# A change to a kernel

A Trainium2 kernel in raw Bass. Each change is traced through the code before it is run; then its result is given, and at the end why.

## The reference

~~~python
import numpy as np
import jax
import jax.numpy as jnp
def _softmax(x, axis=-1):
    return jax.nn.softmax(x, axis=axis)
def _gelu(x):
    return jax.nn.gelu(x, approximate=True)
def _silu(x):
    return jax.nn.silu(x)
def _sigmoid(x):
    return jax.nn.sigmoid(x)
def _layernorm(x, axis=-1, eps=1e-05):
    m = jnp.mean(x, axis=axis, keepdims=True)
    v = jnp.var(x, axis=axis, keepdims=True)
    return (x - m) / jnp.sqrt(v + eps)
def _scatter_add(tgt, idx, src, axis=0):
    return tgt.at[idx].add(src)
def _segment_sum(src, seg, n):
    return jax.ops.segment_sum(src, seg, n)
kernel_name = 'mk_seq_preln_d1_jaxref_r8_d7b363'
def setup_inputs(seed: int=0):
    np.random.seed(seed)
    _w = jnp.asarray
    def _L0_attn_setup():
        import jax, jax.numpy as jnp
        import numpy as np
        NUM_HEADS = 16
        DIM = 128
        key = jax.random.key(seed)
        kx, kwq, kbq, kwk, kbk = jax.random.split(key, 5)
        B, N, C = (2, 256, DIM)
        s = 1.0 / np.sqrt(C)
        return {'x': jax.random.normal(kx, (B, N, C), dtype=jnp.float32), 'Wq': jax.random.normal(kwq, (C, C), dtype=jnp.float32) * s, 'bq': jax.random.normal(kbq, (C,), dtype=jnp.float32) * 0.01, 'Wk': jax.random.normal(kwk, (C, C), dtype=jnp.float32) * s, 'bk': jax.random.normal(kbk, (C,), dtype=jnp.float32) * 0.01}
    _L0_attn_in = _L0_attn_setup()
    def _L0_ffn_setup():
        import jax, jax.numpy as jnp
        import numpy as np
        D_MODEL = 128
        N_EXPERTS = 8
        TOP_K = 2
        FFN_HIDDEN = 4 * D_MODEL
        key = jax.random.key(seed)
        ks = jax.random.split(key, 6)
        def xavier(k, shape):
            fan_in, fan_out = (shape[-2], shape[-1])
            lim = jnp.sqrt(6.0 / (fan_in + fan_out))
            return jax.random.uniform(k, shape, jnp.float32, -lim, lim)
        x = jax.random.normal(ks[0], (4, 256, D_MODEL), jnp.float32)
        w_gate = xavier(ks[1], (N_EXPERTS, D_MODEL))
        W1 = xavier(ks[2], (N_EXPERTS, D_MODEL, FFN_HIDDEN))
        b1 = jnp.zeros((N_EXPERTS, FFN_HIDDEN), jnp.float32)
        W2 = xavier(ks[3], (N_EXPERTS, FFN_HIDDEN, D_MODEL))
        b2 = jnp.zeros((N_EXPERTS, D_MODEL), jnp.float32)
        return {'x': x, 'w_gate': w_gate, 'W1': W1, 'b1': b1, 'W2': W2, 'b2': b2}
    _L0_ffn_in = _L0_ffn_setup()
    _d = {'L0_attn_x': _L0_attn_in['x'], 'L0_attn_Wq': _L0_attn_in['Wq'], 'L0_attn_bq': _L0_attn_in['bq'], 'L0_attn_Wk': _L0_attn_in['Wk'], 'L0_attn_bk': _L0_attn_in['bk'], 'L0_ffn_w_gate': _L0_ffn_in['w_gate'], 'L0_ffn_W1': _L0_ffn_in['W1'], 'L0_ffn_b1': _L0_ffn_in['b1'], 'L0_ffn_W2': _L0_ffn_in['W2'], 'L0_ffn_b2': _L0_ffn_in['b2']}
    _x0 = _d['L0_attn_x']
    _d['L0_attn_x'] = jax.random.normal(jax.random.fold_in(jax.random.key(seed), 1), (4, 512, 128), dtype=_x0.dtype)
    del _x0
    return _d
def reference(L0_attn_x, L0_attn_Wq, L0_attn_bq, L0_attn_Wk, L0_attn_bk, L0_ffn_w_gate, L0_ffn_W1, L0_ffn_b1, L0_ffn_W2, L0_ffn_b2):
    def _L0_attn_ref(x, Wq, bq, Wk, bk):
        import jax, jax.numpy as jnp
        import numpy as np
        NUM_HEADS = 16
        DIM = 128
        B, N, C = x.shape
        H = NUM_HEADS
        Dh = C // H
        q = (x @ Wq + bq).reshape(B, N, H, Dh).transpose(0, 2, 1, 3)
        k = (x @ Wk + bk).reshape(B, N, H, Dh).transpose(0, 2, 1, 3)
        v = k
        scale = C ** (-0.5)
        attn = jnp.einsum('bhnd,bhmd->bhnm', q, k) * scale
        attn = jax.nn.softmax(attn, axis=-1)
        out = jnp.einsum('bhnm,bhmd->bhnd', attn, v)
        return out.transpose(0, 2, 1, 3).reshape(B, N, C)
    def _L0_ffn_ref(x, w_gate, W1, b1, W2, b2):
        import jax, jax.numpy as jnp
        import numpy as np
        D_MODEL = 128
        N_EXPERTS = 8
        TOP_K = 2
        FFN_HIDDEN = 4 * D_MODEL
        B, S, D = x.shape
        flat_x = x.reshape(-1, D)
        gate = jax.nn.softmax(flat_x @ w_gate.T, axis=-1)
        topk_scores, topk_idx = jax.lax.top_k(gate, TOP_K)
        cw = (jax.nn.one_hot(topk_idx, N_EXPERTS, dtype=flat_x.dtype) * topk_scores[..., None]).sum(axis=1)
        h = jax.nn.gelu(jnp.einsum('td,edh->teh', flat_x, W1) + b1, approximate=False)
        y = jnp.einsum('teh,ehd->ted', h, W2) + b2
        out = jnp.einsum('ted,te->td', y, cw)
        return out.reshape(B, S, D)
    x = L0_attn_x
    x = x + _L0_attn_ref(_layernorm(x, axis=-1), L0_attn_Wq, L0_attn_bq, L0_attn_Wk, L0_attn_bk)
    x = x + _L0_ffn_ref(_layernorm(x, axis=-1), L0_ffn_w_gate, L0_ffn_W1, L0_ffn_b1, L0_ffn_W2, L0_ffn_b2)
    return x
_drawn_inputs = setup_inputs
def setup_inputs(seed=0):
    import zlib
    import numpy as np
    out = dict(_drawn_inputs(seed))
    spreads = {'L0_ffn_b1': (0.0, 0.1), 'L0_ffn_b2': (0.0, 0.1)}
    factors = {'L0_attn_bq': 37.686, 'L0_attn_bk': 3.684}
    for name, (base, spread) in spreads.items():
        noise = np.random.default_rng([zlib.crc32(name.encode()), seed]).standard_normal(out[name].shape)
        drawn = base * np.exp(spread * noise) if base else spread * noise
        out[name] = jnp.asarray(drawn.astype(out[name].dtype))
    for name, factor in factors.items():
        out[name] = (out[name] * factor).astype(out[name].dtype)
    return out
~~~

## The kernel

This version passes the check below. Parts that the changes do not touch are left out, as marked.

~~~python
from contextlib import ExitStack
import numpy as np
import concourse.bass as bass
from concourse import mybir
ALU = mybir.AluOpType
ACT = mybir.ActivationFunctionType
AX = mybir.AxisListType
F32 = mybir.dt.float32
F16 = mybir.dt.float16
U32 = mybir.dt.uint32
I32 = mybir.dt.int32
P = 128
WSCALE = 64.0
EPS = 1e-5
def preln_attention_moe(nc, x, wq, bq, wk, bk, w_gate, W1, b1, W2, b2, out):
    B, N, C = x.shape
    H, Dh = 16, C // 16
    E, _, F = W1.shape
    T = N // P
    G = H // 4
    HC = F // P
    NB = 23
    SLOTS_F = NB * P
    NQ = 6
    NF = B // 2
# ... lines 26 to 33 stand in the diff
        def sb(name, shape, dt):
            return ctx.enter_context(nc.sbuf_tensor(name, shape, dt))
        def psum(name, shape, dt):
            return ctx.enter_context(nc.psum_tensor(name, shape, dt))
        def sem(name):
            return ctx.enter_context(nc.semaphore(name))
        xs = [nc.dram_tensor(f"xs{f}", [SLOTS_F, 2 * ROW], F16, kind="Internal").ap() for f in range(NF)]
        yt = [nc.dram_tensor(f"yt{f}", [TOKS + SLOTS_F, C], F32, kind="Internal").ap() for f in range(NF)]
        ident = sb("ident", [P, P], F32)
        ident16 = sb("ident16", [P, P], F16)
        iota8 = sb("iota8", [P, E], F32)
# ... lines 45 to 51 stand in the diff
        wqk = sb("wqk", [P, 2 * C], F32)
        bqk = sb("bqk", [P, 2 * C], F32)
        cols = sb("cols", [P, E], F32)
        w1 = sb("w1", [P, E, F], F32)
        w2 = sb("w2", [P, E, F], F32)
        wpk = sb("wpk", [P, E, WB], F16)
# ... lines 58 to 65 stand in the diff
        ve = sb("ve", [P, 2, T], F32)
        rstd = sb("rstd", [P, 2, T], F32)
        minus = sb("minus", [P, 2, T], F32)
# ... lines 69 to 72 left out
        q_aug = sb("q_aug", [P, 2, T, H, 32], F16)
        k_aug = sb("k_aug", [P, T, H, 32], F16)
        v_aug = sb("v_aug", [P, 2, T, H, 32], F32)
        qT0 = sb("qT0", [P, 2, G, N], F16)
        qT1 = sb("qT1", [P, 2, N], F16)
        kT = sb("kT", [P, G, N], F16)
# ... lines 79 to 83 left out
        x1 = sb("x1", [P, B, T, C], F32)
# ... lines 85 to 94 left out
        wgt = sb("wgt", [P, B, T, 2], F32)
# ... lines 96 to 107 left out
        pos = sb("pos", [P, B, 2, T], U32)
# ... lines 109 to 114 left out
        upto = sb("upto", [P, NB, 2, E], F32)
        exp_s = sb("exp_s", [P, 2, NB], F32)
        exp_f = sb("exp_f", [P, NF, NB], F32)
# ... lines 118 to 124 stand in the diff
        iota8i = grid_i[:, 0:E]
        thr_i = grid_i[:, E:5 * E].rearrange("p (e k) -> p e k", k=4)
# ... lines 127 to 136 stand in the diff
        AV = psum("AV", [P, N], F32)
        MISC = psum("MISC", [P, N], F32)
        MISC16 = MISC[:, :].bitcast(F16)
        SM16 = [s[:, :].bitcast(F16) for s in SM]
        ST16 = [ST[:, 1, i, :].bitcast(F16) for i in range(2)]
        UP = [ST[:, 0, i, :] for i in range(2)]
        Y = [ST[:, 1, i, :] for i in range(2)]
        s_const = sem("s_const")
        s_w = sem("s_w")
        s_rows = sem("s_rows")
        s_wf = [sem("s_w1"), sem("s_w2")]
        s_bst = sem("s_bst")
# ... lines 149 to 151 left out
        s_wz = sem("s_wz")
        s_wfs = sem("s_wfs")
        s_wh = sem("s_wh")
        s_wl = sem("s_wl")
        s_b16 = sem("s_b16")
        s_bh = sem("s_bh")
        s_bl = sem("s_bl")
# ... lines 159 to 162 left out
        misc_full = sem("misc_full")
        misc_free = sem("misc_free")
# ... lines 165 to 187 left out
        chosen_done = sem("chosen_done")
        pos_done = sem("pos_done")
        ex_done = sem("ex_done")
# ... lines 191 to 200 stand in the diff
        y_sent = [[sem(f"y_sent{f}{r}") for r in range(3)] for f in range(NF)]
        yg_in = [sem(f"yg_in{b}") for b in range(B)]
        res_done = sem("res_done")
        out_dma = sem("out_dma")
        dve_chain = sem("dve_chain")
# ... lines 206 to 212 stand in the diff
        W_SLOTS = (0, 1, 2, 7, 8, 9, 12, 13)
        def blocks_after(b):
            return range(NF * NB) if b == B - 1 else range(0)
        def steps(b):
            return NF * NB + LAG if b == B - 1 else 0
        def ring_sent(gq):
            return 16 * sum(group_len(k) for k in range(gq % 3, gq + 1, 3) if k // NQ == gq // NQ)
        def group_of(v):
            return NQ * (v // NB) + v % NB // 4
        def group_len(gq):
            return 4 if gq % NQ < NQ - 1 else NB - 4 * (NQ - 1)
        def group_first(gq):
            return NB * (gq // NQ) + 4 * (gq % NQ)
# ... lines 226 to 231 left out
        for b in range(1, B):
# ... lines 233 to 237 left out
            else:
                IN_SLOT[b].update({15: ("xg", 0)})
        def qr_of_slot(b, s):
            if s in QR:
                return ("qr", b, QR.index(s))
            if b < B - 1 and s == 4 * G - 1:
                return ("qr", b + 1, 0)
            return None
        def misc_of_slot(b, s):
            job, qr = IN_SLOT[b].get(s), qr_of_slot(b, s)
# ... lines 248 to 254 stand in the diff
                    jobs = jobs + [("xg", gq + 1)]
            return jobs
        misc_order = [("rows",), ("qr", 0, 0)]
# ... lines 258 to 262 left out
        misc_no = {job: n for n, job in enumerate(misc_order)}
# ... lines 264 to 274 left out
        def _(sp):
            sp.dma_start(xt[:, 0, :, :], x[0].rearrange("(t p) c -> p t c", p=P)).then_inc(x_in[0], 16)
            sp.dma_start(wqk[:, 0:C], wq).then_inc(s_w, 16)
            sp.dma_start(wqk[:, C:2 * C], wk).then_inc(s_w, 16)
# ... lines 279 to 285 stand in the diff
                         W2.rearrange("e (c p) d -> p e c d", p=P)).then_inc(s_wf[1], 16)
            def spread_k(b, n):
                if b <= 1:
                    sp.wait_ge(s_kTm, b + 1)
                else:
                    sp.wait_ge(exp_done, PAIRS * (b - 1))
                    sp.wait_ge(sm_max, SM_N * (b - 1))
                if b == 0:
                    sp.wait_ge(kT_done, n + 1)
                else:
                    sp.wait_ge(misc_free, misc_no["k", b, n] + 1)
                gs = slice(2 * n, 2 * n + 2)
                for j in range(4):
                    sp.dma_start(kTm[32 * j:32 * j + 32, b % 2, gs, j, :], kT[32 * j:32 * j + 32, gs, :]).then_inc(km_in[n], 16)
# ... lines 300 to 321 stand in the diff
                f = b // 2
                for r in range(3):
                    sp.wait_ge(y_sent[f][r], ring_sent(NQ * f + 3 + r))
                rows_b = slice(2 * N * (b % 2), 2 * N * (b % 2) + 2 * N)
                sp.dma_start(yg[:, b, :, :, :], yt[f][rows_b, :].rearrange("(t p r) c -> p t r c", p=P, r=2)).then_inc(yg_in[b], 16)
            def store_out(b):
                sp.wait_ge(res_done, b + 1)
                sp.dma_start(out[b].rearrange("(t p) c -> p t c", p=P), x1[:, b, :, :]).then_inc(out_dma, 16)
# ... lines 330 to 337 stand in the diff
                    js = slice(j0, min(j0 + 8, NB))
                    sp.dma_start(xs[f].rearrange("(j p) c -> p j c", p=P)[:, js, :], xg[:, 0:js.stop - j0, :]).then_inc(s_fill, 16)
            for b in range(B):
                if b == 1:
                    sp.wait_ge(x1_done, G)
                    sp.dma_start(xt[:, 0, :, :], x[3].rearrange("(t p) c -> p t c", p=P)).then_inc(x_in[3], 16)
# ... lines 344 to 348 left out
            for v in range(RW):
                fetch_weights(v)
            for v in blocks_after(B - 1):
# ... lines 352 to 358 stand in the diff
                        load_results(b)
                if v == NB + 20:
                    for b in (0, 1):
# ... lines 362 to 366 left out
            sp.wait_ge(out_dma, 16 * B)
        @block.gpsimd
        def _(pool):
            chain = [0]
            def link(ins):
                chain[0] += 1
                ins.then_inc(pool_chain, 1)
                pool.wait_ge(pool_chain, chain[0])
            def inv_sqrt(b, ln):
# ... lines 376 to 382 left out
                pool.tensor_tensor(shift[:, ln, :], minus[:, ln, :], rstd[:, ln, :], ALU.mult).then_inc(ln_rstd[ln], 1)
            def add_out(b, g):
                pool.wait_ge(misc_free, misc_no["out", b, g] + 1)
                cols_g = slice(32 * g, 32 * g + 32)
                pool.tensor_tensor(x1[:, b, :, cols_g], xt[:, b % 3, :, cols_g], att[:, :, cols_g], ALU.add).then_inc(x1_done, 1)
            link(pool.memset(ident[:, :], 0.0))
            pool.memset(neg_half[:, :], -0.5).then_inc(s_const, 1)
            pool.affine_select(out=ident[:, :], in_=ident[:, :], compare_op=ALU.not_equal, fill=1.0,
                               base=0, pattern=[[-1, P]], channel_multiplier=1).then_inc(s_const, 1)
            pool.wait_ge(s_const, 2)
            pool.tensor_copy(ident16[:, :], ident[:, :]).then_inc(s_const, 1)
# ... lines 394 to 397 left out
            pool.memset(v_aug[:, :, :, :, :].rearrange("p a t h r -> p (a t h) r")[:, :, 8:9], 1.0).then_inc(s_aug_v, 1)
            pool.iota(iota8i[:, :], pattern=[[1, E]], base=0, channel_multiplier=0)
            pool.iota(thr_i[:, :, :], pattern=[[0, E], [P, 4]], base=0, channel_multiplier=0)
# ... lines 401 to 417 stand in the diff
            pool.memset(xg32[:, :, C:C + 1], float(8 * TOKS)).then_inc(s_zero, 1)
            pool.memset(kTm[:, 1, :, :, :], 0.0).then_inc(s_kTm, 1)
            def lo_part(b, n):
                pool.wait_ge(aug_hi, 5 * b + 2 * n + 1)
                qb = q_aug[:, b % 2, :, :, :]
                dst, hi, c0 = [(k_aug[:, :, :, 16:24], k_aug[:, :, :, 0:8], C), (qb[:, :, :, 8:16], qb[:, :, :, 0:8], 0)][n]
                pool.tensor_tensor(dst, qkf[:, :, c0:c0 + C].rearrange("p t (h d) -> p t h d", d=Dh), hi,
                                   ALU.subtract).then_inc(aug_lo, 1)
            def rest_w1(i):
# ... lines 427 to 439 stand in the diff
            def scatter(b, k):
                r, t = k % 2, k // 2
                if k == 0:
# ... lines 443 to 446 left out
                pool.indirect_dma_start(out=xs[b // 2], out_offset=bass.IndirectOffsetOnAxis(ap=pos[:, b, r, t:t + 1], axis=0),
                                        in_=x2s[:, t, :], in_offset=None,
                                        bounds_check=SLOTS_F - 1).then_inc(scat, 16)
            def send_results(gq):
                f, q = gq // NQ, gq % NQ
                pool.wait_ge(yev_done, gq + 1)
                pool.wait_ge(dest_done, gq + 1)
# ... lines 454 to 495 left out
        def _(act):
            qv = qkf[:, :, 0:C].rearrange("p t (h d) -> p t h d", d=Dh)
            kv = qkf[:, :, C:2 * C].rearrange("p t (h d) -> p t h d", d=Dh)
            def hi_part(b, n):
                if b == 0:
                    act.wait_ge(qk_done, 2)
                else:
                    act.wait_ge(misc_free, misc_no["pr", b, 1] + 1)
# ... lines 504 to 508 left out
                dst, src = [(k_aug[:, :, :, 0:8], kv), (k_aug[:, :, :, 8:16], kv), (qb[:, :, :, 0:8], qv),
                            (qb[:, :, :, 16:24], qv), (vb[:, :, :, 0:8], kv)][n]
                act.activation(dst, src, ACT.Copy).then_inc(aug_hi, 1)
            def first_kT(n):
                act.wait_ge(kT_full, n + 1)
                act.activation(kT[:, 2 * n:2 * n + 2, :].rearrange("p g n -> p (g n)"), SM16[n],
                               ACT.Copy).then_inc(kT_done, 1)
            def take_kT(b, n):
                act.wait_ge(misc_full, misc_no["k", b, n] + 1)
                act.wait_ge(km_in[n], 64 * b)
                act.activation(kT[:, 2 * n:2 * n + 2, :].rearrange("p g n -> p (g n)"), MISC16,
                               ACT.Copy).then_inc(misc_free, 1)
            def take_xT(b):
                act.wait_ge(misc_full, misc_no["x", b] + 1)
                act.activation(xT[:, :], MISC[:, :], ACT.Copy).then_inc(misc_free, 1)
            def take_qT(b, n):
                act.wait_ge(misc_full, misc_no["q", b, n] + 1)
                act.activation(qT0[:, b % 2, 2 * n:2 * n + 2, :].rearrange("p g n -> p (g n)"), MISC16,
                               ACT.Copy).then_inc(misc_free, 1)
            def ln_apply(b, ln):
# ... lines 529 to 532 left out
                src = x1[:, b, :, :] if ln else xt[:, b % 3, :, :]
                for t in range(T):
                    act.activation(xn[:, ln, t, :], src[:, t, :], ACT.Identity, scale=rstd[:, ln, t:t + 1],
                                   bias=shift[:, ln, t:t + 1]).then_inc(ln_done[ln], 1)
            def take_qr(b, g):
                act.wait_ge(misc_full, misc_no["qr", b, g] + 1)
                act.activation(qT1[:, g % 2, :], MISC16[:, 0:N], ACT.Copy).then_inc(misc_free, 1)
            for n in range(4):
                hi_part(0, n)
            for n in range(2):
# ... lines 543 to 549 stand in the diff
                n = group_len(gq)
# ... lines 551 to 560 stand in the diff
                    act.wait_ge(y_sent[(gq - 3) // NQ][gq % 3], ring_sent(gq - 3))
                n = group_len(gq)
                act.activation(ysb[:, gq % 3, 0:n, :].rearrange("p j c -> p (j c)"), Y[gq % 2][:, 0:P * n],
                               ACT.Copy).then_inc(yev_done, 1)
# ... lines 565 to 567 left out
            def take_x2(b):
                act.wait_ge(misc_full, misc_no["x2", b] + 1)
                act.activation(x2f[:, :], MISC[:, :], ACT.Copy).then_inc(misc_free, 1)
# ... lines 571 to 573 left out
                act.activation(x2s[:, :, 0:C], xn[:, 1, :, :], ACT.Copy).then_inc(x2hi_done, 1)
            def take_logits(b):
                act.wait_ge(misc_full, misc_no["lg", b] + 1)
                if b >= 1:
                    act.wait_ge(chosen_done, b)
                act.activation(lgs[:, :, :].rearrange("p t e -> p (t e)"), MISC[:, 0:T * E], ACT.Copy).then_inc(misc_free, 1)
            def take_ranks(b):
                act.wait_ge(misc_full, misc_no["rk", b] + 1)
                if b >= 1:
                    act.wait_ge(pos_done, b)
                act.activation(ranks[:, :], MISC[:, 64:136], ACT.Copy).then_inc(misc_free, 1)
            def split_w1(e):
                act.wait_ge(s_wf[0], 16)
                act.activation(w1[:, e, :], w1[:, e, :], ACT.Copy, scale=WSCALE).then_inc(s_wfs, 1)
# ... lines 588 to 609 stand in the diff
                if job[0] == "q":
                    take_qT(job[1], job[2])
                if job[0] == "k":
# ... lines 613 to 615 left out
                if job[0] == "xg":
                    take_xg(job[1])
                if job[0] == "x2":
                    take_x2(job[1])
                if job[0] == "lg":
                    take_logits(job[1])
                if job[0] == "rk":
                    take_ranks(job[1])
            def take_av(gg):
                act.wait_ge(av_step, 4 * (gg + 1))
                act.activation(avs[:, gg % 2, :], AV[:, :], ACT.Copy).then_inc(av_done, 1)
            def weights(b, s, pr):
# ... lines 628 to 631 left out
                act.activation(probs[:, n % 4, :, :], ST[:, n % 2, :, :], ACT.Exp, scale=SCALE).then_inc(exp_done, 1)
            for b in range(B):
                todo = blocks_after(b)
                for s in slots(b):
# ... lines 636 to 648 left out
                        ln_apply(b - 1, 1)
                    if b == 0 and s in W_SLOTS:
# ... lines 651 to 658 stand in the diff
                        take_av(G * b + s // 4 - 1)
                for i in range(steps(b)):
                    for v in todo[i:i + 1]:
# ... lines 662 to 670 stand in the diff
                            take_y(group_of(v))
                for v in todo[steps(b) - LAG - 1:] if b else []:
                    if v + 1 == group_first(group_of(v)) + group_len(group_of(v)):
                        take_y(group_of(v))
        @block.vector
        def _(dve):
            chain = [0]
            def link(ins):
                chain[0] += 1
                ins.then_inc(dve_chain, 1)
                dve.wait_ge(dve_chain, chain[0])
# ... lines 682 to 685 left out
            def ln_aggregate(ln):
# ... lines 687 to 690 left out
                dve.tensor_scalar(ve[:, ln, :], mv[:, ln, :, 1], EPS, None, ALU.add).then_inc(ln_ve[ln], 1)
            def first_apply():
                dve.wait_ge(ln_rstd[0], 1)
                for t in range(T):
                    dve.tensor_scalar(xn[:, 0, t, :], xt[:, 0, t, :], mv[:, 0, t, 0:1], rstd[:, 0, t:t + 1],
                                      ALU.subtract, ALU.mult).then_inc(ln_done[0], 1)
            def first_add_bias(n):
                dve.wait_ge(qk_full, n + 1)
                dve.tensor_tensor(qkf[:, 2 * n:2 * n + 2, :], SM[n][:, :].rearrange("p (t c) -> p t c", t=2),
                                  bqk[:, :].unsqueeze(1).broadcast_to([P, 2, 2 * C]), ALU.add).then_inc(qk_done, 1)
            def add_bias(b, n):
                dve.wait_ge(misc_full, misc_no["pr", b, n] + 1)
                dve.wait_ge(aug_hi, 5 * b)
                dve.wait_ge(aug_lo, 2 * b)
                dve.tensor_tensor(qkf[:, 2 * n:2 * n + 2, :], MISC[:, :].rearrange("p (t c) -> p t c", t=2),
                                  bqk[:, :].unsqueeze(1).broadcast_to([P, 2, 2 * C]), ALU.add).then_inc(misc_free, 1)
            def first_lo_part(n):
                dve.wait_ge(aug_hi, 2 * n + 1)
                qb = q_aug[:, 0, :, :, :]
                dst, hi, c0 = [(k_aug[:, :, :, 16:24], k_aug[:, :, :, 0:8], C), (qb[:, :, :, 8:16], qb[:, :, :, 0:8], 0)][n]
                dve.tensor_tensor(dst, qkf[:, :, c0:c0 + C].rearrange("p t (h d) -> p t h d", d=Dh), hi,
                                  ALU.subtract).then_inc(aug_lo, 1)
# ... lines 713 to 727 left out
            def take_out(b, g):
                dve.wait_ge(misc_full, misc_no["out", b, g] + 1)
# ... lines 730 to 732 left out
                dve.tensor_tensor(att[:, :, cols_g].rearrange("p t (j d) -> p t j d", d=Dh),
                                  ot[:, :, :, 0:8],
                                  rden[:, g % 2, :, :].unsqueeze(3).broadcast_to([P, T, 4, Dh]),
                                  ALU.mult).then_inc(misc_free, 1)
            def per_tile(a, n):
                return a.unsqueeze(2).broadcast_to([P, T, n])
            def top_values(b):
                dve.wait_ge(misc_free, misc_no["lg", b] + 1)
# ... lines 741 to 751 left out
            def choose(b):
# ... lines 753 to 759 left out
                dve.tensor_tensor(lsh[:, :, :], top[:, :, :], per_tile(top[:, :, 0], E), ALU.subtract).then_inc(lg_shift, 1)
# ... lines 761 to 763 left out
            def count_new(b):
                dve.wait_ge(misc_free, misc_no["rk", b] + 1)
# ... lines 766 to 798 left out
            def place(b):
# ... lines 800 to 802 left out
                link(dve.tensor_reduce(pos_f[:, :, :], pos_p[:, :, :, :], AX.X, ALU.add))
                dve.tensor_copy(pos[:, b, :, :], pos_f[:, :, :]).then_inc(pos_done, 1)
            def compare_ends():
                for h in range(2):
                    last = dve.tensor_tensor(upto[:, :, h, :], ends[:, h, :].unsqueeze(1).broadcast_to([P, NB, E]),
                                             blk[:, :, :], ALU.is_le)
                link(last)
            def name_blocks(f):
                link(dve.tensor_reduce(exp_s[:, 0, :], upto[:, :, :, :].rearrange("p j h e -> p j (h e)"), AX.X, ALU.add))
                link(dve.tensor_scalar(exp_s[:, 1, :], exp_s[:, 0, :], float(E), float(E), ALU.is_ge, ALU.mult))
                link(dve.tensor_tensor(exp_s[:, 0, :], exp_s[:, 0, :], exp_s[:, 1, :], ALU.subtract))
                link(dve.tensor_scalar(exp_f[:, f, :], exp_s[:, 0, :], float(E - 1), None, ALU.min))
# ... lines 815 to 822 stand in the diff
            def gate_weights(b):
                dve.wait_ge(gexp_done, b + 1)
                link(dve.tensor_reduce(gsum[:, :], gexp[:, :, :], AX.X, ALU.add))
# ... lines 826 to 841 stand in the diff
                if job[0] == "out":
                    take_out(job[1], job[2])
# ... lines 844 to 846 left out
            def second_stats(b):
                dve.wait_ge(x1_done, G * (b + 1))
                ln_stats(1, x1[:, b, :, :])
# ... lines 850 to 892 left out
            dve.memset(q_aug[:, 0, :, :, :].rearrange("p t h r -> p (t h r)").bitcast(U32), 0).then_inc(s_aug0, 1)
            dve.memset(k_aug[:, :, :, :].rearrange("p t h r -> p (t h r)").bitcast(U32), 0).then_inc(s_aug0, 1)
# ... lines 895 to 908 left out
            for b in range(B):
                todo = blocks_after(b)
                for s in slots(b):
# ... lines 912 to 922 left out
                    if b == 0 and s == 3:
                        dve.memset(q_aug[:, 1, :, :, :].rearrange("p t h r -> p (t h r)").bitcast(U32), 0).then_inc(s_aug0, 1)
# ... lines 925 to 962 stand in the diff
                for t in range(T):
                    pe.wait_ge(ln_done[0], T * b + t + 1)
                    last = pe.transpose(dst[:, P * t:P * t + P], xn[:, 0, t, :], ident[:, :])
                return last
            def project(t, dst):
                return pe.matmul(dst[:, 256 * (t % 2):256 * (t % 2) + 256], xT[:, P * t:P * t + P], wqk[:, :],
                                 start=True, stop=True)
            def turn_k(b, n, dst):
                pe.wait_ge(aug_hi, 5 * b + 2)
                pe.wait_ge(aug_lo, 2 * b + 1)
                for g in (2 * n, 2 * n + 1):
                    for t in range(T):
                        last = pe.transpose(dst[:, N * (g % 2) + P * t:N * (g % 2) + P * t + P],
# ... lines 976 to 985 left out
            def score_max(b, m):
# ... lines 987 to 990 left out
                if b >= 1 and m % 32 == 0:
                    pe.wait_ge(misc_free, misc_no["q", b, m // 32] + 1)
# ... lines 993 to 1015 left out
            def score_pair(b, s, pr):
# ... lines 1017 to 1020 left out
                if c == 0:
                    pe.wait_ge(misc_free, misc_no["qr", b, g] + 1)
# ... lines 1023 to 1036 left out
            def turn_out(b, g):
                pe.wait_ge(av_done, G * b + g + 1)
                for t in range(T):
# ... lines 1040 to 1050 stand in the diff
                    pe.wait_ge(ln_done[1], T * b + t + 1)
                    last = pe.transpose(MISC[:, P * t:P * t + P], xn[:, 1, t, :], ident[:, :])
                return last
            def logits(b):
                pe.wait_ge(misc_free, misc_no["x2", b] + 1)
                for t in range(T):
                    last = pe.matmul(MISC[:, E * t:E * t + E], x2f[:, P * t:P * t + P], cols[:, :], start=True, stop=True)
                return last
            expert = {}
            def pick_expert(v):
                f, j = v // NB, v % NB
# ... lines 1062 to 1064 left out
            def up(v):
                gq, j = group_of(v), v % NB % 4
                pe.wait_ge(w_in[v % RW], 16 * (v // RW + 1))
# ... lines 1068 to 1079 stand in the diff
                last.then_inc(up_full, 1)
            def down(v):
                gq, j = group_of(v), v % NB % 4
                if v == 0:
                    pe.wait_ge(s_wf[1], 16)
                if j == 0 and gq >= 2:
                    pe.wait_ge(yev_done, gq - 1)
                dst = Y[gq % 2][:, P * j:P * j + P]
                pe.matmul(dst, two[:, :], b2p[:, bass.ds(expert[v], 1), :].rearrange("p a n -> p (a n)"),
                          start=True, stop=False)
                pe.wait_ge(gelu_done, v + 1)
                for c in range(HC):
                    last = pe.matmul(dst, hf[:, v % HR, P * c:P * c + P],
                                     w2[:, bass.ds(expert[v], 1), P * c:P * c + P].rearrange("p a n -> p (a n)"),
                                     start=False, stop=(c == HC - 1))
# ... lines 1095 to 1104 left out
            def fill_misc(job):
                pe.wait_ge(misc_free, misc_no[job])
                if job[0] == "x":
                    last = turn_x(job[1], MISC)
                if job[0] == "pr":
                    pe.wait_ge(misc_free, misc_no["x", job[1]] + 1)
# ... lines 1111 to 1128 left out
                last.then_inc(misc_full, 1)
            pe.wait_ge(s_const, 3)
            pe.wait_ge(s_aug0, 1)
            for _ in range(WARM):
                pe.matmul(AV[:, :], ident16[:, :], q_aug[:, 0, 0, :, :].rearrange("p h r -> p (h r)"), start=True, stop=True)
# ... lines 1134 to 1137 left out
                project(2 * n, SM[n])
                project(2 * n + 1, SM[n]).then_inc(qk_full, 1)
            for n in range(2):
# ... lines 1141 to 1148 stand in the diff
            for b in range(B):
                for s in slots(b):
# ... lines 1151 to 1170 left out
                todo = blocks_after(b)
# ... lines 1172 to 1198 left out
~~~

## The check

Each version is built for the chip and then run in the instruction-level simulator with its race detector on. The run must end, and the outputs must be finite and agree with the reference within bounds. A version can fail by a data race, a semaphore race, a deadlock, NaN or inf, wrong values, a read of memory that it has not written, or a refusal by the build. The simulator fills memory that was never written with NaN and refuses most reads of bytes that still belong to an earlier tile.

## Change 1, to the kernel above

~~~diff
--- before.py
+++ after.py
@@ -26,8 +26,10 @@
     ROW = C + 2
     TOKS = 2 * N * 2
     RW = 6
-    WB = 2 * F + P
+    WB = 2 * F + 2 * HC
     HR = 3
+    XR = 3
+    NROW = E + E * HC
     SCALE = float(C) ** -0.5
     assert C == P and Dh == 8 and N == 512
     with ExitStack() as ctx:
@@ -45,7 +47,6 @@
         neg_half = sb("neg_half", [P, T], F32)
         tri = sb("tri", [P, P], F16)
         ones = sb("ones", [P, P], F16)
-        sel = sb("sel", [P, HC, P], F16)
         two = sb("two", [P, P], F16)
         thr = sb("thr", [P, E, 4], F32)
         blk = sb("blk", [P, NB, E], F32)
@@ -58,8 +59,8 @@
         b2p = sb("b2p", [P, E, P], F16)
         wblk = sb("wblk", [P, RW, WB], F16)
         wblk_flat = wblk[:, :, :].rearrange("p r w -> p (r w)")
-        bst = wblk_flat[0:36, 0:4 * E * P].bitcast(F32).rearrange("p (n e h) -> p n e h", n=2, e=E)
-        bst16 = wblk_flat[0:36, 4 * E * P:6 * E * P].rearrange("p (n e h) -> p n e h", n=2, e=E)
+        bst = wblk_flat[0:33, 0:2 * E * P].bitcast(F32).rearrange("p (e h) -> p e h", e=E)
+        bst16 = wblk_flat[0:33, 2 * E * P:3 * E * P].rearrange("p (e h) -> p e h", e=E)
         xt = sb("xt", [P, 3, T, C], F32)
         stats = sb("stats", [P, 2, T, 6], F32)
         mv = sb("mv", [P, 2, T, 2], F32)
@@ -118,7 +119,7 @@
         exp_i = sb("exp_i", [P, NF, NB + 1], I32)
         same = sb("same", [P, NF, NB], F32)
         dest = sb("dest", [P, NF, NB], U32)
-        xg32 = sb("xg", [P, 8, ROW], F32)
+        xg32 = sb("xg", [P, 4 * XR, ROW], F32)
         xg = xg32[:, :, :].bitcast(F16)
         xgT = sb("xgT", [P, 2, 4, 2, P], F16)
         grid_i = xgT[:, :, :, :, :].rearrange("p q j a n -> p (q j a n)").bitcast(I32)
@@ -127,10 +128,12 @@
         blk_i = grid_i[:, 5 * E:5 * E + NB * E].rearrange("p (j e) -> p j e", e=E)
         spare_i = grid_i[:, 5 * E + NB * E:5 * E + NB * E + NB]
         dest_i = grid_i[:, 480:480 + T]
-        rows = grid_i[0:E, 512:512 + P].bitcast(F32)
+        rows = grid_i[0:NROW, 512:512 + P].bitcast(F32)
         w1_flat = w1[:, :, :].rearrange("p e h -> p (e h)")
         hf = w1_flat[:, 0:HR * F].rearrange("p (r h) -> p r h", r=HR)
         ysb = w1_flat[:, HR * F:(HR + 3) * F].rearrange("p (q j c) -> p q j c", q=3, c=C)
+        hb = w1_flat[:, (HR + 3) * F:(HR + 5) * F].rearrange("p (r h) -> p r h", r=2)
+        b1_all = wpk[:, :, 2 * F:WB].bitcast(F32)
         yg = probs[:, :, :, :].rearrange("p a i n -> p (a i n)").rearrange("p (b t r c) -> p b t r c", b=B, t=T, r=2)
         SM = [psum(f"SM{i}", [P, N], F32) for i in range(2)]
         ST = psum("ST", [P, 2, 2, N], F32)
@@ -191,10 +194,11 @@
         lg_shift = sem("lg_shift")
         gexp_done = sem("gexp_done")
         scat = sem("scat")
-        xg_in = [sem("xg_in0"), sem("xg_in1")]
+        xg_in = [sem(f"xg_in{r}") for r in range(XR)]
         dest_done = sem("dest_done")
         w_in = [sem(f"w_in{i}") for i in range(RW)]
         up_full = sem("up_full")
+        b1_done = sem("b1_done")
         gelu_done = sem("gelu_done")
         down_done = sem("down_done")
         yev_done = sem("yev_done")
@@ -206,7 +210,7 @@
         pool_chain = sem("pool_chain")
         SM_N = 4 * H
         PAIRS = G * 4 * 2
-        LAG = 1
+        LAG = 2
         LEAD = 16
         QR = [-1, 3, 7, 11]
         WARM = 9
@@ -248,7 +252,7 @@
             return [j for j in (job, qr) if j is not None]
         def misc_of_step(b, i):
             todo = blocks_after(b)
-            jobs = {0: [("out", b, 3)], 2: [("x2", b)], 3: [("lg", b)], 4: [("rk", b)]}.get(i, [])
+            jobs = {0: [("out", b, 3)], 3: [("x2", b)], 4: [("lg", b)], 6: [("rk", b)]}.get(i, [])
             for v in todo[i:i + 1]:
                 gq = group_of(v)
                 if v == group_first(gq) + 1 and v - 1 + group_len(gq) in todo:
@@ -279,7 +283,8 @@
             sp.dma_start(bqk[:, 0:C], bq.partition_broadcast(P)).then_inc(s_w, 16)
             sp.dma_start(bqk[:, C:2 * C], bk.partition_broadcast(P)).then_inc(s_w, 16)
             sp.dma_start(w1[:, :, :], W1.rearrange("e d h -> d e h")).then_inc(s_wf[0], 16)
-            sp.dma_start(rows[:, :], w_gate).then_inc(s_rows, 16)
+            sp.dma_start(rows[0:E, :], w_gate).then_inc(s_rows, 16)
+            sp.dma_start(rows[E:NROW, :], b1.rearrange("e (c h) -> (e c) h", h=P)).then_inc(s_rows, 16)
             for b in (1, 2):
                 sp.dma_start(xt[:, b, :, :], x[b].rearrange("(t p) c -> p t c", p=P)).then_inc(x_in[b], 16)
             sp.dma_start(w2[:, :, :].rearrange("p e (c d) -> p e c d", c=HC),
@@ -300,22 +305,22 @@
             def load_slots(gq):
                 f, q = gq // NQ, gq % NQ
                 sp.wait_ge(scat, 16 * 8 * 2 * (f + 1))
-                if gq >= 2:
-                    sp.wait_ge(misc_full, misc_no["xg", gq - 2] + 1)
-                    sp.wait_ge(dest_done, gq - 1)
+                if gq >= XR:
+                    sp.wait_ge(misc_full, misc_no["xg", gq - XR] + 1)
+                    sp.wait_ge(dest_done, gq - XR + 1)
                 js = slice(4 * q, 4 * q + group_len(gq))
-                sp.dma_start(xg[:, 4 * (gq % 2):4 * (gq % 2) + group_len(gq), :],
-                             xs[f].rearrange("(j p) c -> p j c", p=P)[:, js, :]).then_inc(xg_in[gq % 2], 16)
+                sp.dma_start(xg[:, 4 * (gq % XR):4 * (gq % XR) + group_len(gq), :],
+                             xs[f].rearrange("(j p) c -> p j c", p=P)[:, js, :]).then_inc(xg_in[gq % XR], 16)
             def fetch_weights(v):
                 f, j = v // NB, v % NB
                 if v == 0:
                     sp.wait_ge(s_wl, E)
-                    sp.wait_ge(s_bl, 2)
+                    sp.wait_ge(s_bl, 1)
                     sp.wait_ge(s_bh, 2)
                 if j == 0:
                     sp.wait_ge(ex_done, f + 1)
                 if v >= RW:
-                    sp.wait_ge(up_full, v - RW + 1)
+                    sp.wait_ge(b1_done, v - RW + 1)
                 e = sp.value_load(exp_i[0:1, f, j:j + 1], min_val=0, max_val=E - 1)
                 sp.dma_start(wblk[:, v % RW, :], wpk[:, bass.ds(e, 1), :].rearrange("p a w -> p (a w)")).then_inc(w_in[v % RW], 16)
             def load_results(b):
@@ -330,8 +335,7 @@
             for n in range(2):
                 spread_k(0, n)
             for r0 in (0, 32):
-                sp.dma_start(bst[r0:r0 + HC, 0, :, :], b1.rearrange("e (c h) -> c e h", h=P)).then_inc(s_bst, 16)
-                sp.dma_start(bst[r0:r0 + 1, 1, :, :], b2.unsqueeze(0)).then_inc(s_bst, 16)
+                sp.dma_start(bst[r0:r0 + 1, :, :], b2.unsqueeze(0)).then_inc(s_bst, 16)
             sp.wait_ge(s_zero, 1)
             for f in range(NF):
                 for j0 in range(0, NB, 8):
@@ -352,7 +356,7 @@
                 if v + RW in blocks_after(B - 1):
                     fetch_weights(v + RW)
                 gq = group_of(v)
-                if v == group_first(gq) + 2 and gq + 2 < NF * NQ:
+                if v == group_first(gq) and gq + 2 < NF * NQ:
                     load_slots(gq + 2)
                 if v == NB + 10:
                     for b in (0, 1):
@@ -401,17 +405,13 @@
             pool.iota(spare_i[:, :], pattern=[[P, NB]], base=TOKS, channel_multiplier=1)
             pool.iota(dest_i[:, :], pattern=[[2 * P, T]], base=1, channel_multiplier=2)
             pool.iota(blk_i[:, :, :], pattern=[[1, NB], [0, E]], base=0, channel_multiplier=0).then_inc(s_grid, 1)
-            pool.memset(wpk[:, :, 2 * F:WB], 0.0).then_inc(s_wz, 1)
             pool.memset(b2p[:, :, :], 0.0).then_inc(s_wz, 1)
             pool.memset(ones[:, :], 1.0)
             pool.memset(tri[:, :], 1.0)
-            pool.memset(sel[:, :, :], 0.0)
             link(pool.memset(two[:, :], 0.0))
             pool.affine_select(out=tri[:, :], in_=tri[:, :], compare_op=ALU.is_gt, fill=0.0,
                                base=0, pattern=[[1, P]], channel_multiplier=-1)
             for r0 in (0, 32):
-                pool.affine_select(out=sel[:, :, :], in_=sel[:, :, :], compare_op=ALU.not_equal, fill=1.0,
-                                   base=-r0, pattern=[[-1, HC], [0, P]], channel_multiplier=1)
                 link(pool.affine_select(out=two[:, :], in_=two[:, :], compare_op=ALU.not_equal, fill=1.0 / WSCALE,
                                         base=-r0, pattern=[[0, P]], channel_multiplier=1))
             link(pool.memset(xg32[:, :, :], 0.0))
@@ -427,13 +427,11 @@
                 pool.wait_ge(s_wh, i + 1)
                 pool.tensor_tensor(wpk[:, i, F:2 * F], w1[:, i, :], wpk[:, i, 0:F], ALU.subtract).then_inc(s_wl, 1)
             def rest_bias():
-                pool.wait_ge(s_b16, 2)
+                pool.wait_ge(s_b16, 1)
                 pool.wait_ge(s_wl, E)
                 pool.wait_ge(x2lo_done, 1)
-                pool.tensor_tensor(wpk[32:32 + HC, :, 2 * F:WB], bst[32:32 + HC, 0, :, :],
-                                   bst16[32:32 + HC, 0, :, :], ALU.subtract).then_inc(s_bl, 1)
-                pool.tensor_tensor(b2p[32:33, :, :], bst[32:33, 1, :, :], bst16[32:33, 1, :, :], ALU.subtract).then_inc(s_bl, 1)
-                pool.wait_ge(s_bl, 2)
+                pool.tensor_tensor(b2p[32:33, :, :], bst[32:33, :, :], bst16[32:33, :, :], ALU.subtract).then_inc(s_bl, 1)
+                pool.wait_ge(s_bl, 1)
             def rest_x2(b):
                 pool.wait_ge(x2hi_done, b + 1)
                 pool.tensor_tensor(x2s[:, :, C:2 * C], xn[:, 1, :, :], x2s[:, :, 0:C], ALU.subtract).then_inc(x2lo_done, 1)
@@ -543,7 +541,8 @@
                 first_kT(n)
             hi_part(0, 4)
             act.wait_ge(misc_full, misc_no["rows",] + 1)
-            act.activation(cols[:, :], MISC[:, 0:E], ACT.Copy).then_inc(misc_free, 1)
+            act.activation(cols[:, :], MISC[:, 0:E], ACT.Copy).then_inc(s_bh, 1)
+            act.activation(b1_all, MISC[:, E:NROW].rearrange("p (e c) -> p e c", c=HC), ACT.Copy, scale=WSCALE).then_inc(misc_free, 1)
             take_qr(0, 0)
             def take_xg(gq):
                 act.wait_ge(misc_full, misc_no["xg", gq] + 1)
@@ -551,10 +550,10 @@
                 act.activation(xgT[:, gq % 2, 0:n, :, :].rearrange("p j a n -> p (j a n)"), MISC16[:, 0:2 * P * n],
                                ACT.Copy).then_inc(misc_free, 1)
             def gelu(v):
-                act.wait_ge(up_full, v + 1)
+                act.wait_ge(b1_done, v + 1)
                 if v >= HR:
                     act.wait_ge(down_done, v - HR + 1)
-                act.activation(hf[:, v % HR, :], UP[v % 2], ACT.Gelu, scale=1.0 / WSCALE).then_inc(gelu_done, 1)
+                act.activation(hf[:, v % HR, :], hb[:, v % 2, :], ACT.Gelu, scale=1.0 / WSCALE).then_inc(gelu_done, 1)
             def take_y(gq):
                 act.wait_ge(down_done, group_first(gq) + group_len(gq))
                 if gq >= 3:
@@ -588,22 +587,15 @@
                 act.wait_ge(s_wfs, e + 1)
                 act.activation(wpk[:, e, 0:F], w1[:, e, :], ACT.Copy).then_inc(s_wh, 1)
             def split_bias(k):
-                b1_32, b2_32 = slice(32, 32 + HC), slice(32, 33)
                 if k == 0:
-                    act.wait_ge(s_bst, 64)
-                    act.wait_ge(s_wz, 2)
-                    act.activation(bst[b1_32, 0, :, :], bst[b1_32, 0, :, :], ACT.Copy, scale=WSCALE).then_inc(s_wfs, 1)
+                    act.wait_ge(s_bst, 32)
+                    act.wait_ge(s_wz, 1)
+                    act.activation(bst[32:33, :, :], bst[32:33, :, :], ACT.Copy, scale=WSCALE).then_inc(s_wfs, 1)
                 if k == 1:
-                    act.activation(bst[b2_32, 1, :, :], bst[b2_32, 1, :, :], ACT.Copy, scale=WSCALE).then_inc(s_wfs, 1)
+                    act.wait_ge(s_wfs, E + 1)
+                    act.activation(bst16[32:33, :, :], bst[32:33, :, :], ACT.Copy).then_inc(s_b16, 1)
                 if k == 2:
-                    act.wait_ge(s_wfs, E + 2)
-                    act.activation(bst16[b1_32, 0, :, :], bst[b1_32, 0, :, :], ACT.Copy).then_inc(s_b16, 1)
-                if k == 3:
-                    act.activation(bst16[b2_32, 1, :, :], bst[b2_32, 1, :, :], ACT.Copy).then_inc(s_b16, 1)
-                if k == 4:
-                    act.activation(wpk[0:HC, :, 2 * F:WB], bst[0:HC, 0, :, :], ACT.Copy, scale=WSCALE).then_inc(s_bh, 1)
-                if k == 5:
-                    act.activation(b2p[0:1, :, :], bst[0:1, 1, :, :], ACT.Copy, scale=WSCALE).then_inc(s_bh, 1)
+                    act.activation(b2p[0:1, :, :], bst[0:1, :, :], ACT.Copy, scale=WSCALE).then_inc(s_bh, 1)
             def empty_misc(job):
                 if job[0] == "x":
                     take_xT(job[1])
@@ -651,8 +643,8 @@
                         split_w1(W_SLOTS.index(s))
                     if b == 0 and s >= 14:
                         split_bias(s - 14)
-                    if b == 1 and s in (0, 1, 2, 4):
-                        split_bias((0, 1, 2, 4).index(s) + 2)
+                    if b == 1 and s == 0:
+                        split_bias(2)
                     if b >= 1 and s == 11:
                         gate_exp(b - 1)
                     if s % 4 == 0 and G * b + s // 4 >= 1:
@@ -662,9 +654,9 @@
                         gelu(v)
                     for job in misc_of_step(b, i):
                         empty_misc(job)
-                    if i == 1:
+                    if i == 2:
                         ln_apply(b, 1)
-                    if i == 5:
+                    if i == 6:
                         gate_exp(b)
                     for v in todo[i - LAG - 1:i - LAG] if i > LAG else []:
                         if v + 1 == group_first(group_of(v)) + group_len(group_of(v)):
@@ -815,8 +807,8 @@
                 dve.tensor_copy(exp_i[:, f, 0:NB], exp_f[:, f, :]).then_inc(ex_done, 1)
             def name_rows(gq):
                 f, q, n = gq // NQ, gq % NQ, group_len(gq)
-                js, ring = slice(4 * q, 4 * q + n), slice(4 * (gq % 2), 4 * (gq % 2) + n)
-                dve.wait_ge(xg_in[gq % 2], 16 * (gq // 2 + 1))
+                js, ring = slice(4 * q, 4 * q + n), slice(4 * (gq % XR), 4 * (gq % XR) + n)
+                dve.wait_ge(xg_in[gq % XR], 16 * (gq // XR + 1))
                 link(dve.tensor_tensor(same[:, f, js], xg32[:, ring, C + 1], exp_f[:, f, js], ALU.is_equal))
                 link(dve.tensor_tensor(same[:, f, js], xg32[:, ring, C], same[:, f, js], ALU.subtract))
                 dve.tensor_tensor(dest[:, f, js], same[:, f, js], spare[:, js], ALU.min).then_inc(dest_done, 1)
@@ -826,16 +818,24 @@
                 link(dve.reciprocal(grec[:, :], gsum[:, :]))
                 link(dve.scalar_tensor_tensor(out=wgt[:, b, :, :], in0=gexp[:, :, 0:2], scalar=1.0,
                                               in1=per_tile(grec[:, :], 2), op0=ALU.mult, op1=ALU.mult))
-            def finish(b):
-                dve.wait_ge(yg_in[b], 16)
+            def add_b1(v):
+                dve.wait_ge(up_full, v + 1)
+                if v >= 2:
+                    dve.wait_ge(gelu_done, v - 1)
+                dve.tensor_tensor(hb[:, v % 2, :].rearrange("p (c n) -> p c n", c=HC),
+                                  UP[v % 2].rearrange("p (c n) -> p c n", c=HC),
+                                  wblk[:, v % RW, 2 * F:WB].bitcast(F32).unsqueeze(2).broadcast_to([P, HC, P]),
+                                  ALU.add).then_inc(b1_done, 1)
+            def finish(b, r):
+                if r == 0:
+                    dve.wait_ge(yg_in[b], 16)
                 for t in range(T):
-                    last = dve.scalar_tensor_tensor(out=x1[:, b, t, :], in0=yg[:, b, t, 0, :], scalar=wgt[:, b, t, 0:1],
+                    last = dve.scalar_tensor_tensor(out=x1[:, b, t, :], in0=yg[:, b, t, r, :], scalar=wgt[:, b, t, r:r + 1],
                                                     in1=x1[:, b, t, :], op0=ALU.mult, op1=ALU.add)
-                link(last)
-                for t in range(T):
-                    last = dve.scalar_tensor_tensor(out=x1[:, b, t, :], in0=yg[:, b, t, 1, :], scalar=wgt[:, b, t, 1:2],
-                                                    in1=x1[:, b, t, :], op0=ALU.mult, op1=ALU.add)
-                last.then_inc(res_done, 1)
+                if r == 0:
+                    link(last)
+                else:
+                    last.then_inc(res_done, 1)
             def empty_misc(job):
                 if job[0] == "pr":
                     add_bias(job[1], job[2])
@@ -925,38 +925,42 @@
                     if b == 0 and s == 7:
                         read_grid()
                     if b == B - 1 and s == 15:
-                        for gq in range(2):
-                            name_rows(gq)
+                        name_rows(0)
                 for i in range(steps(b)):
+                    for v in todo[i:i + 1]:
+                        add_b1(v)
                     for job in misc_of_step(b, i):
                         empty_misc(job)
-                    if i == 0:
+                    if i == 1:
                         second_stats(b)
                         ln_aggregate(1)
-                    if i == 3:
+                    if i == 4:
                         top_values(b)
                         top_experts()
+                    if i == 5:
                         name_top(b)
                         choose(b)
-                    if i == 4:
+                    if i == 6:
                         count_new(b)
                         add_up()
+                    if i == 7:
                         open_blocks(b)
                         place_experts(b)
                         place(b)
-                    if i == 5:
+                    if i == 8:
                         compare_ends()
+                        gate_weights(b)
+                    if i == 9:
                         name_blocks(1)
-                        gate_weights(b)
                     for v in todo[i:i + 1]:
                         gq = group_of(v)
-                        if v == group_first(gq) + 3 - (group_len(gq) == 3) and gq + 2 < NF * NQ:
-                            name_rows(gq + 2)
-                    if i == NB + 16:
-                        finish(0)
-                        finish(1)
-            finish(2)
-            finish(3)
+                        if v == group_first(gq) + 2 and gq + 1 < NF * NQ:
+                            name_rows(gq + 1)
+                    if NB + 14 <= i < NB + 18:
+                        finish((i - NB - 14) // 2, (i - NB - 14) % 2)
+            for b in (2, 3):
+                for r in range(2):
+                    finish(b, r)
         @block.tensor
         def _(pe):
             def turn_x(b, dst):
@@ -1040,11 +1044,11 @@
                     last = pe.transpose(MISC[:, P * t:P * t + P], avs[:, g % 2, P * t:P * t + P], ident[:, :])
                 return last
             def turn_xg(gq):
-                pe.wait_ge(xg_in[gq % 2], 16 * (gq // 2 + 1))
+                pe.wait_ge(xg_in[gq % XR], 16 * (gq // XR + 1))
                 for j in range(group_len(gq)):
                     for a in range(2):
                         last = pe.transpose(MISC16[:, P * (2 * j + a):P * (2 * j + a) + P],
-                                            xg[:, 4 * (gq % 2) + j, P * a:P * a + P], ident16[:, :])
+                                            xg[:, 4 * (gq % XR) + j, P * a:P * a + P], ident16[:, :])
                 return last
             def turn_x2(b):
                 for t in range(T):
@@ -1068,12 +1072,11 @@
                 if j == 0:
                     pe.wait_ge(misc_free, misc_no["xg", gq] + 1)
                 if v >= 2:
-                    pe.wait_ge(gelu_done, v - 1)
+                    pe.wait_ge(b1_done, v - 1)
                 dst, wb = UP[v % 2], wblk[:, v % RW, :]
-                pe.matmul(dst, wb[:, 2 * F:WB], sel[:, :, :].rearrange("p c n -> p (c n)"), start=True, stop=False)
                 for c in range(HC):
                     col = dst[:, P * c:P * c + P]
-                    pe.matmul(col, wb[:, P * c:P * c + P], xgT[:, gq % 2, j, 0, :], start=False, stop=False)
+                    pe.matmul(col, wb[:, P * c:P * c + P], xgT[:, gq % 2, j, 0, :], start=True, stop=False)
                     pe.matmul(col, wb[:, P * c:P * c + P], xgT[:, gq % 2, j, 1, :], start=False, stop=False)
                     last = pe.matmul(col, wb[:, F + P * c:F + P * c + P], xgT[:, gq % 2, j, 0, :],
                                      start=False, stop=(c == HC - 1))
@@ -1141,8 +1144,8 @@
                 turn_k(0, n, SM16[n]).then_inc(kT_full, 1)
             for n in range(2):
                 turn_q(0, n, ST16[n]).then_inc(qT_full, 1)
-            pe.wait_ge(s_rows, 16)
-            pe.transpose(MISC[:, 0:E], rows[:, :], ident[0:E, 0:E]).then_inc(misc_full, 1)
+            pe.wait_ge(s_rows, 32)
+            pe.transpose(MISC[:, 0:NROW], rows[:, :], ident[0:NROW, 0:NROW]).then_inc(misc_full, 1)
             for m in range(0, LEAD, 2):
                 first_score_max(m)
             fill_misc(("qr", 0, 0))
~~~

### Trace

1. The diff in order.
   - Constants: `WB` 1152 to 1032, new `XR`=3, `NROW`=40, `sel` gone.
   - `bst` and `bst16` hold only b2. `xg32` has 12 rows. `rows` has 40 partitions. `hb` aliases `w1` and `b1_all` aliases `wpk`.
   - Semaphores: three `xg_in`, new `b1_done`, `LAG`=2.
   - Misc jobs x2/lg/rk move to steps 3, 4, 6.
   - SP: second `rows` DMA, `load_slots` on a ring of 3 and issued at `group_first(gq)`, `fetch_weights` waits `b1_done`, two `s_bst` DMAs.
   - Pool: one `s_wz` memset, one bias remainder.
   - ACT: `b1_all` copy, gelu from `hb`, three-part `split_bias`.
   - DVE: `add_b1`, split `finish`, moved steps.
   - PE: `up` without the bias matmul, 40-row transpose.

2. Layouts. `wblk` has 6*1032=6192 halves; `bst` takes 0:2048 and `bst16` 2048:3072. `w1_flat` has 4096 words; `hf` takes 0:1536, `ysb` 1536:3072, `hb` 3072:4096, so no overlap. `rows` at words 512:640 of `grid_i` (1024 words) misses `dest_i` at 480:484 and `spare_i` ending at 247. The fp32 views start at half-word 1024 with even strides 1032 and 6192, so they are 4-byte aligned. Memory falls: `xg32` adds 2080 bytes, while `wpk`, `wblk` and `sel` lose 1920, 1440 and 1024.

3. Is the b1 layout right? Row 8+4e+c holds `b1[e,128c:128c+128]`. The transpose gives MISC[h, 8+4e+c], and `b1_all[h,e,c]` takes 64 times that. `up` puts hidden unit h on the partitions and slots on columns 128c.., so `unsqueeze(2).broadcast_to([P, HC, P])` adds 64*b1 on the correct axis. Gelu scales by 1/64. The values agree. The K=40 transpose and its identity slice have matching sizes, and both DMAs are covered by `s_rows` 32.

4. Who publishes `cols` and `b1_all`? `cols` now increments `s_bh` and the next ACT copy increments `misc_free`. The Trainium skill gives ScalarE a strict FIFO, and PE's `logits` waits on a later ACT `misc_free`. MISC is released only by the second reader. SP waits `s_bh` 2, whose second increment is `split_bias(2)`, after both copies. The DMA therefore reads written `wpk` bytes: all 32 b1 words on all 128 partitions come from one copy, which replaces the removed memset.

5. Bias counts. `s_bst`: two DMAs, 32, waited 32. `s_wz`: one increment, waited 1. `s_wfs`: 8 splits by slot 13, then k=0 at slot 14 makes 9; k=1 waits 9. `s_b16` 1, `s_bl` 1. `b2p` is zeroed before rows 0 and 32 are written. SP overwrites the `bst` alias only after `s_bl` 1 and `s_bh` 2, so both readers have finished.

6. UP and has_written. Each 128-column piece now begins with `start=True`. Per the Trainium skill's PSUM page this clears the bank's bits but not its data. Piece c has finished its three matmuls before piece c+1 starts, so nothing accumulates after a foreign clear. DVE reads one PSUM and one SBUF tensor, which is legal.

7. Rings of `add_b1`. v=0: waits `up_full` 1, writes hb[0]. v=2: waits `gelu_done` 1, so gelu(0) has read hb[0]. `up(2)` waits `b1_done` 1, so UP[0] was read. v=45: `gelu_done` 44 and `up_full` 46. Reloading wblk slot 0 for v=6 waits `b1_done` 1, which follows `up_full` 1, so it covers PE's reads as well as DVE's. The first two `hb` writes overwrite experts 6 and 7 of `w1`; the path `up_full` from `w_in` from `s_wl` 8 orders them after Pool's read.

8. Lag. PE's step loop is left out; the names imply down(i-2). gelu(v) needs `down_done` v-2, that is down(v-3), an earlier step, so HR=3 holds. `take_y` covers v=i-3, up to 44 at i=47; the tail slice `todo[45:]` covers 45. The group 2 wait in `down` is for group 0, evacuated well before.

9. Is the three-way `xg` ring sound? load(2) at v=0 uses fresh rows 8:12. load(3) at v=4 waits misc_full of xg 0 and `dest_done` 1, given by `name_rows(0)` at slot 15. load(4) at v=8 needs `dest_done` 2, from `name_rows(1)` at step 2. load(6) at v=16 needs `dest_done` 4, from step 10. The two consumers are thus finished before each overwrite. `xg_in[gq % 3]` reaches 16*(gq//3+1), and each reload follows waits on the earlier value, so no two increments compete.

10. Can SP block at v=16 on `scat` 512? Weights through v=22 are already issued. `place(3)` runs at DVE step 7, needing only work through v=7. Pool's order is left out, but the first six groups do not need load(6). `name_rows(6)` is at v=22 and job xg 6 at v=21. Weight 23 waits `ex_done` 2, given at step 9. No cycle appears.

11. Moved misc jobs. x1 completes after `out` at step 0; stats at 1, `ln_apply` at 2, x2 at 3, lg at 4, choose at 5, rk at 6. Jobs xg fall at 1, 5, 9, so the engines share an unambiguous order. `add_b1` precedes DVE's jobs and needs only PE's `up(i)` and, from i=2, ACT's gelu(i-2). ACT's gate exponential at 6 follows `lg_shift` from 5; `gate_weights` at 8 follows it.

12. `finish` at i=37..40: SP loads yg at v=33 after the first six groups are sent. r=0 links before r=1 rereads x1; r=1 increments `res_done`. `store_out` at v=43 comes later than both. The split leaves the arithmetic order unchanged.

13. Residual doubt: the `wpk` DMA carries fp32 b1 bits under an fp16 type, where a low half can look like a NaN. A plain copy preserves bits and the only reader bitcasts back to fp32. The printed lines show no arithmetic on that view. The Trainium skill does not say how a checker treats it.

14. Forecast. The riskiest new access is DVE's read of `wblk` beside SP's refill, closed by `fetch_weights` waiting `b1_done, v - RW + 1`. No printed line yields a fault; the remaining risk lies in left-out loops and in the mixed-type copy. A pass is expected.

Verdict before the run: it passes the check (chance of passing: 80 in 100).

### Result

The version produced NaN or inf.

~~~text
NonfiniteError: wpk has 21 nan elements, 0.015897529069767442%
~~~

## Trying a fix

Step 13 found it: 21 of 132096 halves, exactly one 128 by 1032 expert slice of `wpk`, are fp32 b1 low halves that spell fp16 NaN. `fetch_weights` has to move both sides as F32 words, in which the finite fp16 weight pairs stay finite too.

~~~diff
--- before.py
+++ after.py
@@ -323,5 +323,6 @@
                     sp.wait_ge(b1_done, v - RW + 1)
                 e = sp.value_load(exp_i[0:1, f, j:j + 1], min_val=0, max_val=E - 1)
-                sp.dma_start(wblk[:, v % RW, :], wpk[:, bass.ds(e, 1), :].rearrange("p a w -> p (a w)")).then_inc(w_in[v % RW], 16)
+                sp.dma_start(wblk[:, v % RW, :].bitcast(F32),
+                             wpk[:, :, :].bitcast(F32)[:, bass.ds(e, 1), :].rearrange("p a w -> p (a w)")).then_inc(w_in[v % RW], 16)
             def load_results(b):
                 f = b // 2
~~~

An fp32 NaN or inf needs eight exponent ones, so its upper half would already be a non-finite fp16. Finite weight pairs therefore pass, as does b1. Each row is 516 words at a 4-byte boundary, and bytes, waits and counts stay the same. The new risk is the runtime expert index on a bitcast view, where the offset must count words. Faults later in the run could also still appear. Chance of passing: 80 in 100.

The patched version stopped with an error in the simulator.

~~~text
RuntimeError: I-5271: start=True matmul into ST clears the has_written bits of its PSUM bank on partitions 0-127 while an accumulation group is still open there (no stop=True yet): that group's next start=False matmul would overwrite its partial sums instead of accumulating
~~~

### A second try, on top of the first

The first fault is gone: the weight transfer passed, and an accumulation fault that it hid shows. The message names `ST`, whose bank `UP[v % 2]` holds all four 128-column pieces of `up`. The change dropped the bank-wide bias matmul and gave every piece its own `start=True`, but kept `stop=(c == HC - 1)`. Piece 0 runs its three matmuls and stays open, so the `start=True` of piece 1 clears the bits of a bank with an open group. Step 6 saw that each sum is complete by then, but missed that no stop says so. Each piece needs `stop=True` on its third matmul. The printed lines of `down` and `project` already close each group before the next start, so they need no edit.

~~~diff
--- before.py
+++ after.py
@@ -1081,5 +1081,5 @@
                     pe.matmul(col, wb[:, P * c:P * c + P], xgT[:, gq % 2, j, 1, :], start=False, stop=False)
                     last = pe.matmul(col, wb[:, F + P * c:F + P * c + P], xgT[:, gq % 2, j, 0, :],
-                                     start=False, stop=(c == HC - 1))
+                                     start=False, stop=True)
                 last.then_inc(up_full, 1)
             def down(v):
~~~

Each piece now opens, accumulates twice and closes before the next start, so no group is open when the bits are cleared, and the clear leaves finished sums in place. No semaphore count or memory size moves, and `up_full` still follows the last matmul of the fourth piece. The remaining risk is what the early stop hid: the b1 add, the moved steps, the three-way `xg` ring and loops that are left out. Chance of passing: 80 in 100.

The patched version passed the check.

The run confirms both edits together: the F32 views satisfy the finiteness test, and `stop=True` closes each piece. Both edits only quiet the check: the same bytes move, and the matmuls compute the same sums. Nothing of the change is given up, and the patched version was not run on a chip. "has to move both sides as F32 words" is too strong: any view in which the words pass would do.

## Why change 1 failed

The simulator tests a DMA's source for finiteness in the dtype of its view, as the first message and the first try's run show together. In the kernel before the change those columns of `wpk` held genuine fp16 parts of b1, so the F16 view told the truth.

The second message gives another rule: a `start=True` matmul written like those of `up` is refused while a group in its bank, on partitions whose bits it clears, is still open (no `stop=True` yet). Before the change one bank-wide bias matmul opened the bank, and all later matmuls of `up` used `start=False`. On trn2 the last-matmul flag has no observable effect, so there the sums come out alike with or without the added stops.

A chip would likely be unharmed by the F16 view too (not run): memcpy is a DMA's default operation, and here it does not cast, since both sides are `F16`. `add_b1` reads the words back as fp32.

The trace in hindsight. Step 13 reached the exact place but set it aside. It said "a low half can look like a NaN", then went on with "A plain copy preserves bits and the only reader bitcasts back to fp32". That is an argument about the chip, while the check lists "NaN or inf" among its failures. Step 14 was false in "No printed line yields a fault": it kept this as a mere residual risk and wrongly ranked DVE's read of `wblk` as the riskiest new access.

The printed code was enough to see that the DMA's source would hold fp16 NaN patterns, though only the run shows that the simulator tests a DMA's source: `wpk` is declared `F16`, `b1_all` is its F32 view, b1 is random noise with full mantissas, and the `sp.dma_start` in `fetch_weights` names both sides without a bitcast. A random low half is an fp16 NaN about once in 32, so the 128 * 4 = 512 words of one expert should hold about 16, and a NaN was nearly certain in the first fetch.

Step 4 counted the b1 words as written without asking under which dtype the DMA reads them. Step 6 argued rightly that no sum is lost to a foreign clear, but did not compare the four starts with the single `stop=(c == HC - 1)`, which the patched version corrects. The recounted sizes in step 2 and the ring counts in steps 7 and 9 hold.

To carry over. When a change packs fp32 words into an fp16 buffer, check the dtype of every view that later moves those bytes, DMAs included, and estimate how many halves decode as fp16 NaN. A bit-preserving copy can still fail the simulator's finiteness check. When a change adds `start=True` to matmuls on the same partitions of one PSUM bank, count the stops too: for matmuls written like those of `up`, the simulator wants each group closed before the next start there.
